# A change to a kernel

A Trainium2 kernel in raw Bass. Each change is traced through the code before it is run; then its result is given, and at the end why.

## The reference

~~~python
import numpy as np
import jax
import jax.numpy as jnp
def _softmax(x, axis=-1):
    return jax.nn.softmax(x, axis=axis)
def _gelu(x):
    return jax.nn.gelu(x, approximate=True)
def _silu(x):
    return jax.nn.silu(x)
def _sigmoid(x):
    return jax.nn.sigmoid(x)
def _layernorm(x, axis=-1, eps=1e-05):
    m = jnp.mean(x, axis=axis, keepdims=True)
    v = jnp.var(x, axis=axis, keepdims=True)
    return (x - m) / jnp.sqrt(v + eps)
def _scatter_add(tgt, idx, src, axis=0):
    return tgt.at[idx].add(src)
def _segment_sum(src, seg, n):
    return jax.ops.segment_sum(src, seg, n)
kernel_name = 'mk_rec_standalone_d1_rec_r8_61f274'
def setup_inputs(seed: int=0):
    np.random.seed(seed)
    _w = jnp.asarray
    def _rec_inputs():
        import jax
        import jax.numpy as jnp
        _rk = jax.random.key(seed)
        r_x_emb = -0.000849101 + 1.0004 * jax.random.normal(jax.random.fold_in(_rk, 1), (512, 39, 16), jnp.float32)
        return r_x_emb
    r_x_emb = _rec_inputs()
    def _L0_rec_setup():
        import jax, jax.numpy as jnp
        import numpy as np
        NUM_FIELD = 39
        CIN_SIZE = [128, 128]
        EMBED_DIM = 16
        BATCH = 256
        key = jax.random.key(seed)
        k1, k2, k3 = jax.random.split(key, 3)
        x_emb = jax.random.normal(k1, (BATCH, NUM_FIELD, EMBED_DIM), dtype=jnp.float32)
        W0 = jax.random.normal(k2, (CIN_SIZE[0], NUM_FIELD * NUM_FIELD), dtype=jnp.float32) * 0.02
        W1 = jax.random.normal(k3, (CIN_SIZE[1], CIN_SIZE[0] * NUM_FIELD), dtype=jnp.float32) * 0.02
        return {'x_emb': x_emb, 'W0': W0, 'W1': W1}
    _L0_rec_all = _L0_rec_setup()
    _L0_rec_in = {k: v for k, v in _L0_rec_all.items() if k in ('W0', 'W1')}
    del _L0_rec_all
    return {'r_x_emb': r_x_emb, 'L0_rec_W0': _L0_rec_in['W0'], 'L0_rec_W1': _L0_rec_in['W1']}
def reference(r_x_emb, L0_rec_W0, L0_rec_W1):
    import jax
    import jax.numpy as jnp
    def _L0_rec_ref(x_emb, W0, W1):
        import jax, jax.numpy as jnp
        import numpy as np
        NUM_FIELD = 39
        CIN_SIZE = [128, 128]
        EMBED_DIM = 16
        BATCH = 256
        B, F, D = x_emb.shape
        x = x_emb
        outs = []
        for W in (W0, W1):
            last = x.shape[1]
            inter = (x[:, :, None, :] * x_emb[:, None, :, :]).reshape(B, last * F, D)
            x = jnp.einsum('bid,hi->bhd', inter, W)
            outs.append(x.sum(axis=-1))
        return jnp.concatenate(outs, axis=-1)
    y = _L0_rec_ref(r_x_emb, L0_rec_W0, L0_rec_W1)
    return y
_drawn_inputs = setup_inputs
def setup_inputs(seed=0):
    import zlib
    import numpy as np
    out = dict(_drawn_inputs(seed))
    spreads = {}
    factors = {}
    for name, (base, spread) in spreads.items():
        noise = np.random.default_rng([zlib.crc32(name.encode()), seed]).standard_normal(out[name].shape)
        drawn = base * np.exp(spread * noise) if base else spread * noise
        out[name] = jnp.asarray(drawn.astype(out[name].dtype))
    for name, factor in factors.items():
        out[name] = (out[name] * factor).astype(out[name].dtype)
    return out
~~~

## The kernel

This version passes the check below.

~~~python
from contextlib import ExitStack
import concourse.bass as bass
import numpy as np
from concourse import mybir
F32 = mybir.dt.float32
F32R = mybir.dt.float32r
ALU = mybir.AluOpType
ACT = mybir.ActivationFunctionType
P = 128
B = 512
F = 39
D = 16
H = 128
COLS = B * D
CW = 512
CHUNKS = COLS // CW
GROUP = P // D
GROUPS = CW // P
FO = F + 1
GW = GROUP * FO
FULL = 6
TILES = FULL + 1
STEPS = TILES // 2 + 1
HALF = B // 2
PARTS = 3
PJ = F // PARTS
XS = 3
ROW_FIELD = (list(range(F)) + list(range(64 - F)) + list(range(F)) + list(range(64 - F, F)))
ROW_FIELD += list(range(P - len(ROW_FIELD)))
SQUARE_ROWS = (0, 32, 64, 96)
def plan_pairs():
    room = {i: FULL * ROW_FIELD.count(i) for i in range(F)}
    owned = {i: [] for i in range(F)}
    def place(pair, seen):
        for i in sorted(set(pair), key=lambda i: len(owned[i]) - room[i]):
            if i in seen:
                continue
            seen.add(i)
            if len(owned[i]) < room[i]:
                owned[i].append(pair)
                return True
            for other in list(owned[i]):
                if other[0] != other[1] and place(other, seen):
                    owned[i].remove(other)
                    owned[i].append(pair)
                    return True
        return False
    for i in range(F):
        for j in range(i + 1, F):
            assert place((i, j), set())
    squares = [i for i in range(F) if not place((i, i), set())]
    assert len(squares) == F * (F + 1) // 2 - FULL * P
    pairs = []
    for i in ROW_FIELD:
        pairs.append([(i, sum(pair) - i) for pair in (owned[i].pop() for _ in range(FULL))])
    return pairs, squares
def build(nc, x_rows, x_groups, placing, identity, owner, w0_ij, w0_ji, w1, out):
    ctx = ExitStack()
    with ctx:
        def sb(name, shape, dt=F32):
            return ctx.enter_context(nc.sbuf_tensor(name, shape, dt))
        def ps(name, shape):
            return ctx.enter_context(nc.psum_tensor(name, shape, F32))
        def sem(name):
            return ctx.enter_context(nc.semaphore(name))
        with nc.sbuf_tensor("landed", [P, (3 * TILES + F) * H], F32) as landed:
            placing_in = landed[:, 0:TILES * H]
            w0_in = landed[:, TILES * H:2 * TILES * H].rearrange("p (t n) -> p t n", n=H)
            w0_ji_in = landed[:, 2 * TILES * H:3 * TILES * H].rearrange("p (t n) -> p t n", n=H)
            w1_in = landed[:, 3 * TILES * H:].rearrange("p (j n) -> p j n", n=H)
        p_high = sb("p_high", [P, FO, HALF], F32R)
        p_low = sb("p_low", [P, FO, HALF], F32R)
        w0_high = sb("w0_high", [P, TILES, H], F32R)
        w0_low = sb("w0_low", [P, FULL, H], F32R)
        w1_high = sb("w1_high", [P, F, H], F32R)
        w1_low = sb("w1_low", [P, F, H], F32R)
        place = sb("place", [P, TILES, P], F32R)
        ident = sb("ident", [P, P])
        ones8 = sb("ones8", [P, GROUP])
        x_in = sb("x_in", [P, XS * CW])
        x_split = sb("x_split", [P, 2, CW], F32R)
        z = sb("z", [P, 2, 2 * CW])
        squares = sb("squares", [P, CW])
        z_high = sb("z_high", [P, TILES, CW], F32R)
        z_low = sb("z_low", [P, FULL, CW], F32R)
        x1 = sb("x1", [P, CW])
        x1t_high = sb("x1t_high", [P, CW], F32R)
        x1t_low = sb("x1t_low", [P, CW], F32R)
        xg_in = sb("xg_in", [P, 2, GROUPS, F])
        xg = sb("xg", [P, 2, 2, GROUPS, F], F32R)
        blocks = sb("blocks", [P, 2, 2, GROUPS, GW], F32R)
        sums = sb("sums", [P, 2, HALF])
        placed = [ps(f"placed{k}", [P, 2 * CW]) for k in range(2)]
        x1_acc = [ps(f"x1_acc{k}", [P, CW]) for k in range(2)]
        turned = x1_acc
        p_acc = [ps(f"p_acc{k}", [P, CW]) for k in range(2)]
        out_acc = p_acc[1][:, 0:HALF]
        constants_in = [sem(f"constants_in{k}") for k in range(3)]
        w0_loaded = sem("w0_loaded")
        w1_loaded = [sem(f"w1_loaded{n}") for n in range(PARTS)]
        weights_high = sem("weights_high")
        weights_low = sem("weights_low")
        w0_summed = sem("w0_summed")
        place_ready = sem("place_ready")
        blocks_zero = sem("blocks_zero")
        blocks_ones = sem("blocks_ones")
        x_loaded = [sem(f"x_loaded{k}") for k in range(2)]
        xg_loaded = [sem(f"xg_loaded{k}") for k in range(2)]
        x_high_done = sem("x_high_done")
        x_low_done = sem("x_low_done")
        xg_high_done = sem("xg_high_done")
        xg_low_done = sem("xg_low_done")
        blocks_loaded = [sem(f"blocks_loaded{k}") for k in range(2)]
        placed_done = sem("placed_done")
        z_done = sem("z_done")
        squares_done = sem("squares_done")
        high_done = sem("high_done")
        low_a_done = sem("low_a_done")
        low_b_done = sem("low_b_done")
        step_done = sem("step_done")
        x1_out = sem("x1_out")
        x1_turned = sem("x1_turned")
        turned_high = sem("turned_high")
        turned_low = sem("turned_low")
        p_done = sem("p_done")
        p_high_done = sem("p_high_done")
        p_low_done = sem("p_low_done")
        out_done = sem("out_done")
        out_copied = sem("out_copied")
        x1_sums = sem("x1_sums")
        stored = sem("stored")
        W0_DONE = 3
        W1_DONE = W0_DONE + PARTS
        MIDDLE, END = CHUNKS // 4, CHUNKS // 2 - 1
        block = ctx.enter_context(nc.Block())
        def slot(c):
            return bass.ds((c % XS) * CW, CW)
        def batch(c, g):
            return bass.ds((c % (CHUNKS // 2)) * (GROUPS * GROUP) + g * GROUP, GROUP)
        def seen(m, k):
            return min(2 * m + k, 2) if isinstance(m, int) else 2
        def middle(m, k):
            return isinstance(m, int) and (m, k) == (MIDDLE, 1)
        def last_two(m, k):
            last = ((m, 0) if k == 1 else (m - 1, 1)) if seen(m, k) >= 1 else None
            return last, (m - 1, k) if seen(m, k) >= 2 else None
        def following(m, k):
            return (m, 1) if k == 0 else (m + 1, 0)
        last_acc = [a[:, 0:GW] for a in (*p_acc, *placed)]
        @block.sync
        def _(sp):
            def load_x(c, k):
                sp.dma_start(x_in[:, slot(c)], x_rows[:, bass.ds(c * CW, CW)]).then_inc(x_loaded[k], 16)
            def load_xg(c, k):
                sp.dma_start(xg_in[:, k], x_groups[:, bass.ds(c * GROUPS, GROUPS), :])\
                    .then_inc(xg_loaded[k], 16)
            def chunk(m, k, load_ahead=True, load_g=True):
                c = 2 * m + k
                if load_ahead:
                    to, at = (c + XS) % XS * CW, (c + XS) * CW
                    if not isinstance(m, int):
                        to, at = sp.snap(to), sp.snap(at)
                    sp.wait_ge(x_low_done, c + 1)
                    sp.wait_ge(z_done, 3 * c + 3)
                    sp.wait_ge(x_loaded[1 - k], 16 * (m + 1 + k))
                    sp.dma_start(x_in[:, bass.ds(to, CW)], x_rows[:, bass.ds(at, CW)])\
                        .then_inc(x_loaded[1 - k], 16)
                sp.wait_ge(xg_high_done, c + 1)
                sp.wait_ge(xg_low_done, c + 1)
                if load_g:
                    load_xg(c + 2, k)
                if seen(m, k) == 0:
                    sp.wait_ge(blocks_ones, 2 * GROUPS)
                if seen(m, k) >= 2:
                    sp.wait_ge(p_done, GROUPS * (c - 1))
                for b in range(GROUP):
                    rows = slice(D * b, D * b + D)
                    sp.dma_start(blocks[rows, k, :, :, FO * b:FO * b + F].bitcast(F32),
                                 xg[rows, k].bitcast(F32)).then_inc(blocks_loaded[k], 16)
            def store(h):
                sp.wait_ge(x1_sums, h + 1)
                sp.dma_start(out[0:H, h * HALF:(h + 1) * HALF], sums[:, 0, :]).then_inc(stored, 16)
                sp.wait_ge(out_copied, h + 1)
                sp.dma_start(out[H:2 * H, h * HALF:(h + 1) * HALF], sums[:, 1, :]).then_inc(stored, 16)
            sp.dma_start(placing_in, placing[:, :]).then_inc(constants_in[0], 16)
            load_x(0, 0)
            sp.dma_start(w0_in, w0_ij[:, :, :]).then_inc(w0_loaded, 16)
            sp.dma_start(w0_ji_in, w0_ji[:, :, :]).then_inc(w0_loaded, 16)
            load_x(1, 1)
            sp.dma_start(ident[:, :], identity[:, :]).then_inc(constants_in[1], 16)
            sp.dma_start(ones8[:, :], owner[:, :]).then_inc(constants_in[2], 16)
            for k in range(2):
                load_xg(k, k)
            sp.wait_ge(x_loaded[0], 16)
            load_x(2, 0)
            for n in range(PARTS):
                at = slice(n * PJ, (n + 1) * PJ)
                sp.dma_start(w1_in[:, at, :], w1[:, at, :]).then_inc(w1_loaded[n], 16)
            chunk(0, 0)
            chunk(0, 1)
            with sp.Fori(1, MIDDLE) as m:
                chunk(m, 0)
                chunk(m, 1)
            chunk(MIDDLE, 0)
            chunk(MIDDLE, 1)
            store(0)
            chunk(END - 2, 0)
            chunk(END - 2, 1)
            chunk(END - 1, 0)
            chunk(END - 1, 1, load_ahead=False)
            chunk(END, 0, load_ahead=False, load_g=False)
            chunk(END, 1, load_ahead=False, load_g=False)
            store(1)
            sp.wait_ge(stored, 4 * 16)
        @block.gpsimd
        def _(pool):
            def split_x(m, k):
                pool.wait_ge(x_high_done, 2 * m + k + 1)
                lower = x_split[64:P, k, :]
                pool.tensor_tensor(lower, x_in[64:P, slot(2 * m + k)], lower.bitcast(F32), ALU.subtract)\
                    .then_inc(x_low_done, 1)
            def split_xg(m, k):
                c = 2 * m + k
                pool.wait_ge(xg_high_done, c + 1)
                if seen(m, k) >= 2:
                    pool.wait_ge(blocks_loaded[k], 16 * GROUP * m)
                pool.tensor_tensor(xg[:, k, 1], xg_in[:, k], xg[:, k, 0].bitcast(F32), ALU.subtract)\
                    .then_inc(xg_low_done, 1)
            def low(m, k, s):
                c = 2 * m + k
                pool.wait_ge(high_done, STEPS * c + s + 1)
                if seen(m, k) >= 1:
                    pool.wait_ge(step_done, STEPS * (c - 1) + s + 1)
                pool.tensor_tensor(z_low[:, 2 * s + 1, :], z[:, (k + s) % 2, CW:2 * CW],
                                   z_high[:, 2 * s + 1, :].bitcast(F32), ALU.subtract)\
                    .then_inc(low_b_done, 1)
            def chunk(m, k, split_next=True, more=True):
                c = 2 * m + k
                low(m, k, 1)
                split_xg(m, k)
                low(m, k, 2)
                pool.wait_ge(high_done, STEPS * c + STEPS)
                pool.wait_ge(low_b_done, STEPS * c + STEPS - 1)
                lower = z_high[64:P, TILES - 1, :]
                pool.tensor_tensor(lower, squares[64:P, :], lower.bitcast(F32), ALU.subtract)\
                    .then_inc(low_b_done, 1)
                if split_next:
                    split_x(m + 1, k)
                    pool.wait_ge(x_low_done, c + 3)
                if more:
                    pool.wait_ge(low_b_done, STEPS * c + STEPS)
                    low(*following(m, k), 0)
            pool.memset(blocks[:, :, :, :, :].bitcast(F32), 0.0).then_inc(blocks_zero, 1)
            pool.wait_ge(blocks_zero, 1)
            split_x(0, 0)
            split_x(0, 1)
            pool.wait_ge(x_low_done, 2)
            low(0, 0, 0)
            chunk(0, 0)
            chunk(0, 1)
            with pool.Fori(1, END) as m:
                chunk(m, 0)
                chunk(m, 1)
            chunk(END, 0, split_next=False)
            chunk(END, 1, split_next=False, more=False)
        @block.scalar
        def _(act):
            def split_x(m, k):
                c = 2 * m + k
                act.wait_ge(x_loaded[k], 16 * (m + 1))
                if seen(m, k) >= 2:
                    act.wait_ge(placed_done, STEPS * (c - 1))
                act.activation(x_split[:, k, :], x_in[:, slot(c)], ACT.Copy).then_inc(x_high_done, 1)
            def split_xg(m, k):
                c = 2 * m + k
                act.wait_ge(xg_loaded[k], 16 * (m + 1))
                if seen(m, k) >= 2:
                    act.wait_ge(blocks_loaded[k], 16 * GROUP * m)
                act.activation(xg[:, k, 0], xg_in[:, k], ACT.Copy).then_inc(xg_high_done, 1)
            def high(m, k, s):
                c = 2 * m + k
                act.wait_ge(z_done, 3 * c + s + 1)
                if seen(m, k) >= 1:
                    act.wait_ge(step_done, STEPS * (c - 1) + s + 1)
                act.activation(z_high[:, 2 * s:2 * s + 2, :], z[:, (k + s) % 2, :], ACT.Copy)\
                    .then_inc(high_done, 1)
            def square(m, k):
                c = 2 * m + k
                act.wait_ge(placed_done, STEPS * (c + 1))
                if seen(m, k) >= 1:
                    act.wait_ge(step_done, STEPS * c)
                    act.wait_ge(low_b_done, STEPS * c)
                act.activation(squares[64:P, :], placed[1][64:P, 0:CW], ACT.Square).then_inc(squares_done, 1)
                act.wait_ge(squares_done, c + 1)
                act.activation(z_high[:, TILES - 1, :], placed[1][:, 0:CW], ACT.Square).then_inc(high_done, 1)
            def x1_to_sbuf(m, k):
                c = 2 * m + k
                act.wait_ge(step_done, STEPS * (c + 1))
                if seen(m, k) >= 1:
                    act.wait_ge(x1_turned, c)
                act.activation(x1[:, :], x1_acc[k][:, :], ACT.Copy).then_inc(x1_out, 1)
            def turned_to_high(m, k):
                c = 2 * m + k
                act.wait_ge(x1_turned, c + 1)
                if seen(m, k) >= 1:
                    act.wait_ge(p_done, GROUPS * c)
                act.activation(x1t_high[:, :], turned[k][:, :], ACT.Copy).then_inc(turned_high, 1)
            def p_to_high(m, k, g, acc=None):
                c = 2 * m + k
                acc = p_acc[g % 2][:, 0:GW] if acc is None else acc
                act.wait_ge(p_done, GROUPS * c + g + 1)
                act.activation(p_high[:, :, batch(c, g)], acc.rearrange("p (b j) -> p j b", b=GROUP),
                               ACT.Copy).then_inc(p_high_done, 1)
            def split_w1(part):
                act.wait_ge(w1_loaded[part], 16)
                at = slice(part * PJ, (part + 1) * PJ)
                act.activation(w1_high[:, at, :], w1_in[:, at, :], ACT.Copy).then_inc(weights_high, 1)
            def out_to_sbuf(h):
                act.wait_ge(out_done, h + 1)
                if h >= 1:
                    act.wait_ge(stored, 2 * 16 * h)
                act.activation(sums[:, 1, :], out_acc, ACT.Copy).then_inc(out_copied, 1)
            def chunk(m, k, split_next=True, more=True):
                last, before = last_two(m, k)
                then = following(m, k)
                split_xg(m, k)
                if before:
                    p_to_high(*before, 2)
                high(m, k, 2)
                if before:
                    p_to_high(*before, 3)
                if last:
                    turned_to_high(*last)
                square(m, k)
                if middle(m, k):
                    high(*then, 0)
                    split_x(m + 1, k)
                    out_to_sbuf(0)
                    act.wait_ge(x1_sums, 1)
                    p_to_high(*last, 0)
                else:
                    if seen(m, k) == 1:
                        act.wait_ge(weights_low, W1_DONE)
                    if last:
                        p_to_high(*last, 0)
                    if more:
                        high(*then, 0)
                    if split_next:
                        split_x(m + 1, k)
                if last:
                    p_to_high(*last, 1)
                if more:
                    high(*then, 1)
                x1_to_sbuf(m, k)
            act.wait_ge(constants_in[0], 16)
            act.activation(place[:, :, :], placing_in, ACT.Copy).then_inc(place_ready, 1)
            split_x(0, 0)
            split_x(0, 1)
            act.wait_ge(w0_summed, 1)
            act.activation(w0_high[:, :, :], w0_in, ACT.Copy).then_inc(weights_high, 1)
            act.wait_ge(constants_in[2], 16)
            act.wait_ge(blocks_zero, 1)
            for k in range(2):
                for g in range(GROUPS):
                    act.activation(blocks[:, k, 0, g, F::FO], ones8[:, :], ACT.Copy).then_inc(blocks_ones, 1)
            high(0, 0, 0)
            high(0, 0, 1)
            chunk(0, 0)
            for part in range(PARTS):
                split_w1(part)
            chunk(0, 1)
            with act.Fori(1, MIDDLE) as m:
                chunk(m, 0)
                chunk(m, 1)
            chunk(MIDDLE, 0)
            chunk(MIDDLE, 1)
            with act.Fori(MIDDLE + 1, END) as m:
                chunk(m, 0)
                chunk(m, 1)
            chunk(END, 0, split_next=False)
            chunk(END, 1, split_next=False, more=False)
            p_to_high(END, 0, 2)
            p_to_high(END, 0, 3)
            turned_to_high(END, 1)
            for g in range(GROUPS):
                p_to_high(END, 1, g, acc=last_acc[g])
            out_to_sbuf(1)
        @block.vector
        def _(dve):
            def product(m, k, s):
                c = 2 * m + k
                dve.wait_ge(placed_done, STEPS * c + s + 1)
                if s == 2:
                    dve.wait_ge(low_a_done, 3 * c + 1)
                    dve.wait_ge(low_b_done, STEPS * c + 1)
                elif seen(m, k) >= 1:
                    dve.wait_ge(low_a_done, 3 * (c - 1) + s + 2)
                    dve.wait_ge(low_b_done, STEPS * (c - 1) + s + 2)
                dve.tensor_tensor(z[:, (k + s) % 2, :].rearrange("p (t n) -> p t n", t=2),
                                  placed[s % 2][:, :].rearrange("p (t n) -> p t n", t=2),
                                  x_in[:, slot(c)].unsqueeze(1).to_broadcast([P, 2, CW]),
                                  ALU.mult).then_inc(z_done, 1)
            def low(m, k, s):
                c = 2 * m + k
                dve.wait_ge(high_done, STEPS * c + s + 1)
                if seen(m, k) >= 1:
                    dve.wait_ge(step_done, STEPS * (c - 1) + s + 1)
                dve.tensor_tensor(z_low[:, 2 * s, :], z[:, (k + s) % 2, 0:CW],
                                  z_high[:, 2 * s, :].bitcast(F32), ALU.subtract).then_inc(low_a_done, 1)
            def turned_to_low(m, k):
                dve.wait_ge(turned_high, 2 * m + k + 1)
                dve.tensor_tensor(x1t_low[:, :], turned[k][:, :], x1t_high[:, :].bitcast(F32), ALU.subtract)\
                    .then_inc(turned_low, 1)
            def p_to_low(m, k, g, acc=None):
                c = 2 * m + k
                acc = p_acc[g % 2][:, 0:GW] if acc is None else acc
                dve.wait_ge(p_high_done, GROUPS * c + g + 1)
                dve.tensor_tensor(p_low[:, :, batch(c, g)], acc.rearrange("p (b j) -> p j b", b=GROUP),
                                  p_high[:, :, batch(c, g)].bitcast(F32), ALU.subtract)\
                    .then_inc(p_low_done, 1)
            def split_w1(part):
                dve.wait_ge(weights_high, 2 + part)
                at = slice(part * PJ, (part + 1) * PJ)
                dve.tensor_tensor(w1_low[:, at, :], w1_in[:, at, :], w1_high[:, at, :].bitcast(F32),
                                  ALU.subtract).then_inc(weights_low, 1)
            def sum_x1(h):
                dve.wait_ge(p_low_done, GROUPS * CHUNKS // 2 * (h + 1))
                if h >= 1:
                    dve.wait_ge(stored, 2 * 16 * h)
                dve.tensor_tensor(sums[:, 0, :], p_high[:, F, :].bitcast(F32), p_low[:, F, :].bitcast(F32),
                                  ALU.add).then_inc(x1_sums, 1)
            def chunk(m, k, more=True):
                last, before = last_two(m, k)
                then = following(m, k)
                product(m, k, 2)
                low(m, k, 1)
                if before:
                    p_to_low(*before, 2)
                if before:
                    p_to_low(*before, 3)
                if last:
                    turned_to_low(*last)
                low(m, k, 2)
                if more:
                    product(*then, 0)
                if middle(m, k):
                    sum_x1(0)
                if last:
                    p_to_low(*last, 0)
                if more:
                    product(*then, 1)
                    low(*then, 0)
                if last:
                    p_to_low(*last, 1)
            dve.wait_ge(w0_loaded, 2 * 16)
            dve.tensor_tensor(w0_in, w0_in, w0_ji_in, ALU.add).then_inc(w0_summed, 1)
            dve.wait_ge(weights_high, 1)
            dve.tensor_tensor(w0_low[:, :, :], w0_in[:, 0:FULL, :], w0_high[:, 0:FULL, :].bitcast(F32),
                              ALU.subtract).then_inc(weights_low, 1)
            for at in (SQUARE_ROWS[1], SQUARE_ROWS[3]):
                part = w0_high[at:at + 32, FULL, :]
                dve.tensor_tensor(part, w0_in[at:at + 32, FULL, :], part.bitcast(F32), ALU.subtract)\
                    .then_inc(weights_low, 1)
            product(0, 0, 0)
            product(0, 0, 1)
            low(0, 0, 0)
            chunk(0, 0)
            for part in range(PARTS):
                split_w1(part)
            chunk(0, 1)
            with dve.Fori(1, MIDDLE) as m:
                chunk(m, 0)
                chunk(m, 1)
            chunk(MIDDLE, 0)
            chunk(MIDDLE, 1)
            with dve.Fori(MIDDLE + 1, END) as m:
                chunk(m, 0)
                chunk(m, 1)
            chunk(END, 0)
            chunk(END, 1, more=False)
            p_to_low(END, 0, 2)
            p_to_low(END, 0, 3)
            turned_to_low(END, 1)
            for g in range(GROUPS):
                p_to_low(END, 1, g, acc=last_acc[g])
            sum_x1(1)
        @block.tensor
        def _(pe):
            def put_fields(m, k, s):
                c = 2 * m + k
                if s == 0:
                    pe.wait_ge(x_low_done, c + 1)
                if s == 0 and seen(m, k) >= 1:
                    pe.wait_ge(z_done, 3 * c)
                if s == 1 and seen(m, k) >= 1:
                    pe.wait_ge(high_done, STEPS * c)
                if s >= 2:
                    pe.wait_ge(z_done, 3 * c + s - 1)
                for n, t in enumerate(range(2 * s, min(2 * s + 2, TILES))):
                    mm = pe.matmul(placed[s % 2][:, n * CW:(n + 1) * CW], place[:, t, :], x_split[:, k, :],
                                   start=True, stop=True)
                mm.then_inc(placed_done, 1)
            def layer0(m, k, s):
                c = 2 * m + k
                if s == 0 and seen(m, k) >= 2:
                    pe.wait_ge(turned_low, c - 1)
                pe.wait_ge(low_b_done, STEPS * c + s + 1)
                acc = x1_acc[k][:, :]
                if s == STEPS - 1:
                    mm = pe.matmul(acc, w0_high[:, FULL, :], z_high[:, FULL, :], start=False, stop=True)
                else:
                    pe.wait_ge(low_a_done, 3 * c + s + 1)
                    for t in (2 * s, 2 * s + 1):
                        pe.matmul(acc, w0_high[:, t, :], z_high[:, t, :], start=(t == 0), stop=False)
                        pe.matmul(acc, w0_high[:, t, :], z_low[:, t, :], start=False, stop=False)
                        mm = pe.matmul(acc, w0_low[:, t, :], z_high[:, t, :], start=False, stop=False)
                mm.then_inc(step_done, 1)
            def turn_x1(m, k):
                c = 2 * m + k
                pe.wait_ge(x1_out, c + 1)
                for g in range(GROUPS):
                    at = slice(g * P, (g + 1) * P)
                    mm = pe.transpose(turned[k][:, at], x1[:, at], ident[:, :])
                mm.then_inc(x1_turned, 1)
            def group(m, k, g, acc=None):
                c = 2 * m + k
                if g == 0:
                    pe.wait_ge(turned_low, c + 1)
                    pe.wait_ge(blocks_loaded[k], 16 * GROUP * (m + 1))
                if acc is None:
                    acc = p_acc[g % 2][:, 0:GW]
                    if g >= 2 or seen(m, k) >= 1:
                        pe.wait_ge(p_low_done, GROUPS * c + g - 1)
                rows = slice(g * P, (g + 1) * P)
                x_high, x_low = (blocks[:, k, n, g, :] for n in range(2))
                pe.matmul(acc, x1t_high[:, rows], x_high, start=True, stop=False)
                pe.matmul(acc, x1t_high[:, rows], x_low, start=False, stop=False)
                pe.matmul(acc, x1t_low[:, rows], x_high, start=False, stop=True).then_inc(p_done, 1)
            def layer1(h):
                pe.wait_ge(p_low_done, GROUPS * CHUNKS // 2 * (h + 1))
                pe.wait_ge(weights_low, W1_DONE)
                for j in range(F):
                    pe.matmul(out_acc, w1_high[:, j, :], p_high[:, j, :], start=(j == 0), stop=False)
                    pe.matmul(out_acc, w1_high[:, j, :], p_low[:, j, :], start=False, stop=False)
                    mm = pe.matmul(out_acc, w1_low[:, j, :], p_high[:, j, :], start=False, stop=(j == F - 1))
                mm.then_inc(out_done, 1)
            def chunk(m, k, ahead=True):
                last, before = last_two(m, k)
                for s in range(STEPS):
                    layer0(m, k, s)
                    if s == 0:
                        put_fields(m, k, STEPS - 1)
                        if before:
                            group(*before, GROUPS - 1)
                        if last:
                            turn_x1(*last)
                        continue
                    if ahead:
                        put_fields(*following(m, k), s - 1)
                    if middle(m, k) and s == 1:
                        layer1(0)
                    if middle(m, k) and s == 2:
                        pe.wait_ge(out_copied, 1)
                    if last:
                        group(*last, s - 1)
            pe.wait_ge(place_ready, 1)
            for s in range(STEPS - 1):
                put_fields(0, 0, s)
            pe.wait_ge(weights_low, W0_DONE)
            pe.wait_ge(constants_in[1], 16)
            chunk(0, 0)
            chunk(0, 1)
            with pe.Fori(1, MIDDLE) as m:
                chunk(m, 0)
                chunk(m, 1)
            chunk(MIDDLE, 0)
            chunk(MIDDLE, 1)
            with pe.Fori(MIDDLE + 1, END) as m:
                chunk(m, 0)
                chunk(m, 1)
            chunk(END, 0)
            chunk(END, 1, ahead=False)
            group(END, 0, GROUPS - 1)
            turn_x1(END, 1)
            for g in range(GROUPS):
                if g < 2:
                    pe.wait_ge(p_low_done, GROUPS * (CHUNKS - 1) + g - 1)
                group(END, 1, g, acc=last_acc[g])
            layer1(1)
def kernel(r_x_emb, L0_rec_W0, L0_rec_W1):
    import concourse.bacc as bacc
    from concourse.bass_utils import run_bass_kernel_spmd
    x, w0, w1 = (np.asarray(a) for a in (r_x_emb, L0_rec_W0, L0_rec_W1))
    pairs, squares = plan_pairs()
    placing = np.zeros((P, TILES, P), np.float32)
    for p in range(P):
        for t in range(FULL):
            placing[[pairs[p][t][1], 64 + pairs[p][t][1]], t, p] = 1
    for at in SQUARE_ROWS:
        for n, i in enumerate(squares):
            placing[[i, 64 + i], FULL, at + n] = 1
    owner = np.repeat(np.eye(GROUP, dtype=np.float32), D, axis=0)
    w0 = w0.reshape(H, F, F)
    w0_ij, w0_ji = (np.zeros((P, TILES, H), np.float32) for _ in range(2))
    for p in range(P):
        for t, (i, j) in enumerate(pairs[p]):
            w0_ij[p, t] = w0[:, i, j]
            if i != j:
                w0_ji[p, t] = w0[:, j, i]
    for at in SQUARE_ROWS:
        for n, i in enumerate(squares):
            w0_ij[at + n, FULL] = w0[:, i, i]
    ins = {
        "x_rows": x.transpose(1, 0, 2).reshape(F, COLS)[ROW_FIELD],
        "x_groups": x.transpose(0, 2, 1).reshape(B // GROUP, P, F).transpose(1, 0, 2),
        "placing": placing.reshape(P, TILES * P),
        "identity": np.eye(P, dtype=np.float32),
        "owner": owner,
        "w0_ij": w0_ij,
        "w0_ji": w0_ji,
        "w1": w1.reshape(H, H, F).transpose(1, 2, 0),
    }
    ins = {name: np.ascontiguousarray(a) for name, a in ins.items()}
    nc = bacc.Bacc("TRN2", target_bir_lowering=False, num_devices=1)
    args = [nc.dram_tensor(name, a.shape, F32, kind="ExternalInput").ap() for name, a in ins.items()]
    out = nc.dram_tensor("out_t", (2 * H, B), F32, kind="ExternalOutput").ap()
    build(nc, *args, out)
    r = run_bass_kernel_spmd(nc, [ins], core_ids=[0])
    return np.ascontiguousarray(r.results[0]["out_t"].T)
~~~

## The check

Each version is built for the chip and then run in the instruction-level simulator with its race detector on. The run must end, and the outputs must be finite and agree with the reference within bounds. A version can fail by a data race, a semaphore race, a deadlock, NaN or inf, wrong values, a read of memory that it has not written, or a refusal by the build. The simulator fills memory that was never written with NaN and refuses most reads of bytes that still belong to an earlier tile.

## Change 1, to the kernel above

~~~diff
--- before.py
+++ after.py
@@ -244,12 +244,12 @@
                 lower = z_high[64:P, TILES - 1, :]
                 pool.tensor_tensor(lower, squares[64:P, :], lower.bitcast(F32), ALU.subtract)\
                     .then_inc(low_b_done, 1)
-                if split_next:
-                    split_x(m + 1, k)
-                    pool.wait_ge(x_low_done, c + 3)
                 if more:
                     pool.wait_ge(low_b_done, STEPS * c + STEPS)
                     low(*following(m, k), 0)
+                if split_next:
+                    pool.wait_ge(low_b_done, STEPS * c + STEPS + 1)
+                    split_x(m + 1, k)
             pool.memset(blocks[:, :, :, :, :].bitcast(F32), 0.0).then_inc(blocks_zero, 1)
             pool.wait_ge(blocks_zero, 1)
             split_x(0, 0)
~~~

### Trace

1. One hunk, in the GpSimd `chunk`. `split_x(m + 1, k)` moves from before `low(*following(m, k), 0)` to after it. `pool.wait_ge(x_low_done, c + 3)` is removed. `pool.wait_ge(low_b_done, STEPS * c + STEPS + 1)` is added before `split_x`. Touched: `x_split[64:P, k]`, `x_in` slots, `z_low[:, 1]`, `z`, `z_high`; semaphores `low_b_done`, `x_low_done`, `x_high_done`, `high_done`, `step_done`. No new shape, operand or buffer.

2. Constants: STEPS = 7 // 2 + 1 = 4, CHUNKS = 16, END = 7, MIDDLE = 4. Only GpSimd increments `low_b_done`. The prologue `low(0, 0, 0)` gives 1. Chunk c adds `low` 1, `low` 2, the squares subtraction (4c+4) and the next `low` 0 (4c+5). Is the new wait 4c+5 reachable? c=0: 5; c=9: 41; c=13: 57. Chunks 14 and 15 have `split_next=False`. Each value is the increment of the instruction issued just before, and the next incrementer comes after the wait, so 4c+5 names one instruction.

3. Does `low(c+1, 0)` now depend on `split_x(c+2)`? It waits `high_done >= 4(c+1)+1` and `step_done >= 4c+1`. ScalarE `high(*then, 0)` waits `z_done >= 3(c+1)+1`, from `product(*then, 0)`, which waits `placed_done >= 4(c+1)+1`. That is `put_fields(c+1, 0)`, waiting `x_low_done >= c+2`. This comes from `split_x(c+1)`, issued at the end of GpSimd chunk c-1 (the prologue for c=0). Nothing ahead of these on ScalarE, VectorE or TensorE needs c+3. ScalarE issues `high(*then, 0)` before `split_x(m + 1, k)` in both branches, the order GpSimd now follows.

4. Who needs `x_low_done = c+3`? TensorE `put_fields(c+2, 0)`, in its chunk c+1 at s=1, after `layer0(c+1, 0)` (4c+5) and `layer0(c+1, 1)` (4c+6, from `low(c+1, 1)` in GpSimd chunk c+1, behind `split_x(c+2)`). `split_x(c+2)` waits `x_high_done >= c+3`; ScalarE's copy needs `x_loaded` and `placed_done >= 4(c+1)`, reached in TensorE chunk c. The sync queue's `load_ahead` in chunk c+2 waits for c+3, while the load of x chunk c+2 was issued in its chunk c-1 after `x_low_done >= c`. For c=9 (middle), ScalarE runs `high`, `split_x`, then `out_to_sbuf(0)`, so the copy does not wait on `layer1`. The wait graph has no cycle.

5. What did the removed wait order? It made `split_x(c+2)` complete before any later GpSimd instruction. Now the neighbours behind it are `low(c+1, 1)`, `split_xg`, `low(c+1, 2)` and the squares subtraction. They write `z_low[:, 3]`, `xg[:, k, 1]`, `z_low[:, 5]`, `z_high[64:P, 6]` and read `z`, `xg_in`, `xg`, `squares`, `z_high`. None is `x_split` or `x_in`. The Trainium skill, "GPSIMD Engine Reference", warns that consecutive Pool instructions are no barrier between cores; with disjoint bytes there is nothing stale to read.

6. Can two increments of `x_low_done` be confused? `split_x(c+3)` is issued after the wait 4(c+1)+5. That value needs `low(c+2, 0)`, which follows `high(c+2, 0)`, `product`, and `put_fields(c+2, 0)`, whose line `pe.wait_ge(x_low_done, c + 1)` asks for c+3 there. So `split_x(c+2)` has completed first: c=0 gives value 3 before 4, c=12 gives 15 before 16. For the last one, `split_x(15)` in chunk 13, value 16 is awaited by `put_fields(15, 0)`. The prologue keeps `wait_ge(x_low_done, 2)`.

7. Are the cross-engine accesses of `split_x(c+2)` still ordered? Write of `x_split[64:P, k]`: after ScalarE's copy by `x_high_done >= c+3`, and that copy follows TensorE's reads of chunk c by `placed_done >= 4(c+1)`. TensorE's next read waits `x_low_done`. The next ScalarE overwrite, chunk c+4, waits `placed_done >= 4(c+3)`, downstream of that read. Read of `x_in` slot (c+2)%3: the DMA that refills it, in sync chunk c+2, waits `x_low_done >= c+3`. For c=0: slot 2, refilled with chunk 5 after value 3.

8. Does `low(c+1, 0)` lose a guard by running earlier? It formerly inherited `x_high_done >= c+3`. It reads `z[:, (k+s)%2, CW:]` and `z_high[:, 1]`, covered by `high_done >= 4(c+1)+1`, which follows `z_done`. It overwrites `z_low[:, 1]`, last read by `layer0(c, 0)`, covered by `step_done >= 4c+1`. The retained `wait_ge(low_b_done, STEPS * c + STEPS)` completes the squares subtraction before increment 4c+5. Its own waits suffice.

9. The loop `Fori(1, END)` holds the same number of waits of the same form as the retained one, and no memory grows. The riskiest point is `split_x(c+2)` left in flight with no GpSimd wait on it; TensorE's `pe.wait_ge(x_low_done, c + 1)` closes it before the next increment and before any read, and `sp.wait_ge(x_low_done, c + 1)` guards the slot refill. No race or cycle was found, and the arithmetic is unchanged, so this version should pass.

Verdict before the run: it passes the check (chance of passing: 90 in 100).

### Result

The version failed with a data race.

~~~text
RaceCondition: Serialization hazard (Pool instruction with Q7 core 0 reading SBUF partitions 64-79 then Pool instruction with Q7 core 4 reading SBUF partitions 64-79): the earlier instruction is Pool instruction #15 and engine Pool is only synchronized with Pool instructions through #14 when the current instruction issues; two Q7 cores both reading, or both writing, the same 16 SBUF partitions at the same time can corrupt data and hang the Pool engine (seen on trn2 hardware). Make the Pool engine wait for the earlier instruction's completion before it issues the current one.
Earlier instruction:
I-353 :  PL TensorTensor wait:S[x_high_done]>=3 out=[dt.float32r@x_split_set+65536:[[1024, 64], [1, 512]]] in=[dt.float32@x_in_set+99328:[[1536, 64], [1, 512]], dt.float32@x_split_set+65536:[[1024, 64], [1, 512]]] op=AluOpType.subtract  update:S[x_low_done]++1
Current instruction:
I-356 :  PL TensorTensor wait:S[step_done]>=2 out=[dt.float32r@z_low_set+1536:[[3072, 128], [1, 512]]] in=[dt.float32@z_set+512:[[2048, 128], [1, 512]], dt.float32@z_high_set+1536:[[3584, 128], [1, 512]]] op=AluOpType.subtract  update:S[low_b_done]++1
~~~

## Trying a fix

The message pairs two Pool instructions. The earlier, #15 (I-353), is `split_x` of x chunk 2: it waits `x_high_done` >= 3, starts at partition 64 and reads slot 2 of `x_in`. The current one (I-356) is `low(0, 1, 1)`: `step_done` >= 2, start partition 0, output `z_low[:, 3]`. Cores are counted from an operand's start, so core 0 serves partitions 64-79 in the first and core 4 in the second. Disjoint bytes do not help. Change 1 waits for `low` 0 before `split_x`, but its deletion of `pool.wait_ge(x_low_done, c + 3)` leaves nothing after it; Pool is synchronized only through #14. A repair must wait for that subtraction before the next chunk's `low` 1. Placed directly behind `split_x`, inside `if split_next:`, one wait covers every chunk and keeps the new order.

~~~diff
--- before.py
+++ after.py
@@ -251,4 +251,5 @@
                     pool.wait_ge(low_b_done, STEPS * c + STEPS + 1)
                     split_x(m + 1, k)
+                    pool.wait_ge(x_low_done, c + 3)
             pool.memset(blocks[:, :, :, :, :].bitcast(F32), 0.0).then_inc(blocks_zero, 1)
             pool.wait_ge(blocks_zero, 1)
~~~

Each switch of start partition in GpSimd's `chunk` now has a wait: `low` 2 before the squares subtraction, that before `low` 0, `low` 0 before `split_x`, and `split_x` before the next `low` 1. Value c+3 is the increment just issued, 3 for c=0 and 16 for c=13, so it is reachable. `split_x` already stood ahead of `low` 1 in the queue, so no new dependency on another engine arises. The remaining risk is a fault of the reordering that this one hid. Chance of passing: 94 in 100.

The patched version passed the check.

The run confirms that one completion wait behind `split_x` removes the reported hazard and that the check finds no second fault behind it; the patched version was not run on a chip. The patch cures the fault: the `64:P` subtraction completes before the next chunk's `low` 1 issues. The new order, `low` 0 before `split_x`, stays. Given up is only the overlap of `split_x` with what follows it on GpSimd. No other place needs mending.

## Why change 1 failed

The rule comes from the message: two Q7 cores must not both read, or both write, the same 16 SBUF partitions at the same time, whatever bytes they touch. `high_done` and `step_done`, for which the next chunk's `low` 1 waits, do not depend on the completion of the `split_x` just issued.

In the original kernel `pool.wait_ge(x_low_done, c + 3)` gave that protection, and `pool.wait_ge(low_b_done, STEPS * c + STEPS)` does the same for the squares subtraction. The message reports possible corruption and hangs on trn2; no chip run is shown.

The trace in hindsight. Step 5 went wrong: "with disjoint bytes there is nothing stale to read." It found the removed wait and named `low(c+1, 1)` among the neighbours behind it, then compared only buffers, as if shared bytes were the only hazard on GpSimd, and left the partition ranges out.

The printed code signalled otherwise. Both `64:P` subtractions in `chunk` were separated from 128-partition neighbours by waits on semaphores that GpSimd itself increments: `low_b_done` at `STEPS * c + STEPS - 1` and `STEPS * c + STEPS`, and `x_low_done` at `c + 3`. No shared written bytes explain them. The change put a wait before `split_x` and dropped the one after; the patched version has both.

Step 9 inherited the error: TensorE's `pe.wait_ge(x_low_done, c + 1)` orders TensorE's read, not the next GpSimd issue. The semaphore values in steps 2 and 6 hold, but they have no bearing on this race.

To carry over. When GpSimd instructions are reordered or a wait on GpSimd's own semaphore is removed, check that two instructions whose read operands, or whose written operands, start at different partitions and share partitions are separated by a completion wait, even where the buffers are disjoint. Here these are the instructions on `64:P` and those on all 128 partitions.
